# A change to a kernel

A Trainium2 kernel in raw Bass. Each change is traced through the code before it is run; then its result is given, and at the end why.

## The inputs

From the reference program:

~~~python
kernel_name = 'mk_adj_preln_d2_adj_r2_31dd20'
~~~

The reference program's inputs, by name, type and shape:

~~~text
x: float32 [5120, 64]
adj: float32 [5120, 5120]
L0_gnn_W_u: float32 [64, 64]
L0_gnn_diag_u: float32 [2048]
L0_gnn_par_u: float32 [2]
L0_gnn_W_i: float32 [64, 64]
L0_gnn_diag_i: float32 [3072]
L0_gnn_par_i: float32 [2]
L0_gnn_ln_gamma: float32 [64]
L0_gnn_ln_beta: float32 [64]
L1_gnn_weight: float32 [4, 64, 64]
L1_gnn_bias: float32 [64]
~~~

## The kernel

This version passes the check below. Parts that the changes do not touch are left out, as marked.

~~~python
import concourse.bass as bass
from concourse import mybir
from contextlib import ExitStack
F32 = mybir.dt.float32
F32R = mybir.dt.float32r
ALU = mybir.AluOpType
ACT = mybir.ActivationFunctionType
P = 128
N = 5120
D = 64
NT = N // P
NU = 2048
RB = 512
NB = N // RB
TB = RB // P
CW = 256
CR = 1024
CA = N // CR
NJ = N // CW
SA = CA * 4
OCT = 8
NO = NT // OCT
# ... lines 23 to 26 left out
Q_NEXT = 17
HEAD = 4
LEAD = [(8, 8), (9, 9), (7, 7), (8, 9), (7, 9), (7, 8)]
PAIRS = NB // 2
S_B = NJ * SA
S_C = S_B + NB * NB * 4
S_D = S_C + NB * (NB + 1) // 2 * 4
S_END = S_D + NB * (NB + 1) // 2 * 4
def pieces_beside(q):
    first = SA - Q_NEXT
# ... lines 37 to 40 left out
def build(nc, x, adj, W_u, diag_u, par_u, W_i, diag_i, par_i, gamma, beta, weight, bias, out):
    ctx = ExitStack()
    with ctx:
        def sb(name, shape, dt=F32):
            return ctx.enter_context(nc.sbuf_tensor(name, shape, dt))
        def pb(name, shape):
            return ctx.enter_context(nc.psum_tensor(name, shape, F32))
        def sem(name):
            return ctx.enter_context(nc.semaphore(name))
        nat = sb("nat", [P, NB, 2048])
# ... lines 51 to 57 stand in the diff
        rowwise.close()
        hi = sb("hi", [P, 4, RB], F32R)
        lo = sb("lo", [P, 4, RB], F32R)
        phase_a = ExitStack()
        e_hl = phase_a.enter_context(nc.sbuf_tensor("e_hl", [P, NT, P], F32R))
        n_hi = phase_a.enter_context(nc.sbuf_tensor("n_hi", [P, NR, 2 * CW], F32R))
# ... lines 64 to 96 stand in the diff
        xin = outacc
        psT = pb("psT", [P, 4, RB])
        acc = pb("acc", [P, 2, RB])
        fin = pb("fin", [P, 2 * RB])
# ... lines 101 to 107 stand in the diff
        transposed, hi_ready, lo_ready, strip_used = (
            sem("transposed"), sem("hi_ready"), sem("lo_ready"), sem("strip_used"))
        n_hi_ready, n_lo_ready, n_used = sem("n_hi_ready"), sem("n_lo_ready"), sem("n_used")
        t_ready, t_copied, t_row, t_hi, t_split = (sem(n) for n in ("t_ready", "t_copied", "t_row", "t_hi", "t_split"))
        e_hi, e_split = sem("e_hi"), sem("e_split")
        acc_free = sem("acc_free")
# ... lines 114 to 123 stand in the diff
        out_ready, out_sent = sem("out_ready"), sem("out_sent")
        def f32(ap):
# ... lines 126 to 132 stand in the diff
        x_v = x.rearrange("(t p) d -> p t d", p=P)
        def used_before_d(slot):
            return 2 * NB + 1 + min(NB - HEAD, slot + 1)
# ... lines 136 to 138 left out
        def _(sp):
            for o in range(NO):
                tiles = slice(o * OCT, (o + 1) * OCT)
# ... lines 142 to 184 left out
            with sp.Fori(0, PAIRS) as m:
# ... lines 186 to 192 left out
                for j in range(PAIRS):
# ... lines 194 to 196 left out
                    else:
                        with sp.If(m > j - 1):
                            load_b(j, m * RB, m + (used_before_d(slot) + 1), slot)
# ... lines 200 to 225 stand in the diff
            nc.gpsimd.tensor_tensor(r_D[:, :], wk[:, 3, :], wk[:, 3, :], ALU.add).then_inc(consts, 1)
            def n_low(u, slot, m):
                pool.wait_ge(n_hi_ready, u + 1)
                nc.gpsimd.tensor_tensor(n_lo[:, m, :].unsqueeze(1), nat[:, slot, m * 2 * CW:(m + 1) * 2 * CW],
                                        f32(n_hi[:, m, :]).unsqueeze(1), ALU.subtract).then_inc(n_lo_ready, 1)
# ... lines 231 to 240 left out
                    n_low(c * NR + ((NJ - 1) * UA + m), bass.ds(c + CA, 1), m)
            pool.wait_ge(par_in, 16 * 7)
            pool.wait_ge(h0_ready, NO)
# ... lines 244 to 266 stand in the diff
                for b, row in ((0, m * -1 + (NB - 1)), (1, m)):
                    pool.wait_ge(out_ready, m * 2 + (b + 1))
                    pool.dma_start(out[bass.ds(row * RB, RB), :].rearrange("(m p) d -> p m d", p=P),
                                   outacc[:, bass.ds(row * TB, TB), :]).then_inc(out_sent, 16)
            pool.wait_ge(out_sent, 16 * NB)
        @block.scalar
        def _(act):
            act.dma_start(dg_row[0:NU // P, :], diag_u.rearrange("(t p) -> t p", p=P)).then_inc(par_in, 16)
            act.dma_start(dg_row[NU // P:NT, :], diag_i.rearrange("(t p) -> t p", p=P)).then_inc(par_in, 16)
            for n, v in enumerate((par_u, par_i)):
# ... lines 277 to 282 stand in the diff
                nc.scalar.activation(hi[:, k, :], psT[:, k, :], ACT.Copy).then_inc(hi_ready, 1)
            def n_high(u, slot, m, level=None, wait=True):
                if level is not None:
                    act.wait_ge(loaded[slot], level)
# ... lines 287 to 340 left out
                    hi_strip(j * SA + (q + 4), q % 4)
            with act.Fori(0, NJ // 2 - 1) as it:
                block_a(it * 2, 0, it * 16 + 16, it * 16 + 32)
# ... lines 344 to 350 stand in the diff
                    nc.scalar.activation(std[:, 0, b, :], mv[:, 0, b, :, 1], ACT.Sqrt, bias=eps[:, :]).then_inc(std2, 1)
                o = step - 1
                if 0 <= o < NO:
                    act.wait_ge(rs2, o + 1)
# ... lines 355 to 361 stand in the diff
                if 0 <= o < NO:
                    act.wait_ge(x1_ready, o + 1)
                    nc.scalar.activation(std[:, 1, o % 2, :], mv[:, 1, o % 2, :, 1], ACT.Sqrt,
# ... lines 365 to 388 stand in the diff
                    act.wait_ge(fin_ready, row)
                nc.scalar.activation(accS[:, :], acc[:, bank, :], ACT.Copy).then_inc(acc_copied, 1)
# ... lines 391 to 435 stand in the diff
                row_of_strips(base, NB - m, 0, m * 2 + (2 * NB - 1))
                base = act.snap(m * (4 * NB) + (S_D + 4 * NB))
                row_of_strips(base, m + 1, 1, m * 2 + 2 * NB)
# ... lines 439 to 443 left out
        def _(dve):
            link_at = [0]
            def link(ins):
# ... lines 447 to 453 stand in the diff
                for m in range(OCT):
                    last = nc.vector.bn_aggr(mv[:, which, b, m, :], stats[:, which, b, m, :])
                last.then_inc(done, 1)
            def scales(which, b, done):
                link(nc.vector.reciprocal(rs[:, which, b, :], std[:, which, b, :]))
                nc.vector.scalar_tensor_tensor(out=nmr[:, which, b, :], in0=mv[:, which, b, :, 0], scalar=-1.0,
                                               in1=rs[:, which, b, :], op0=ALU.mult, op1=ALU.mult).then_inc(done, 1)
# ... lines 461 to 504 left out
            def lo_strip(s, k):
                dve.wait_ge(hi_ready, s + 1)
                nc.vector.tensor_tensor(lo[:, k, :], psT[:, k, :], f32(hi[:, k, :]), ALU.subtract).then_inc(lo_ready, 1)
# ... lines 508 to 532 left out
                        add_group(j, 2 * (CA - 1) + k // 2, k // 2)
            with dve.Fori(0, NJ // 2 - 1) as it:
                block_a(it * 2, 0)
# ... lines 536 to 549 stand in the diff
                    if o >= 2:
                        dve.wait_ge(hn_ready, o - 1)
# ... lines 552 to 565 stand in the diff
                    if o >= 2:
                        dve.wait_ge(T0_ready, o - 1)
# ... lines 568 to 590 stand in the diff
            def event_c(r):
                rows = bass.ds((NB - 1) * TB - r * TB, TB)
                dve.wait_ge(fin_ready, r + (NB + 1))
                dve.wait_ge(fin_a, NB)
                dve.wait_ge(rows_ready, r + NB)
# ... lines 596 to 605 stand in the diff
                dve.wait_ge(rows_hi, r + (NB + 1))
                nc.vector.tensor_tensor(uw_lo[:, rows, 0:D], t2[:, :, :], f32(uw_hi[:, rows, 0:D]),
                                        ALU.subtract).then_inc(rows_ready, 1)
            def event_d(r, n):
                rows = bass.ds(r * TB, TB)
                dve.wait_ge(fin_ready, n + (2 * NB + 1))
                nc.vector.tensor_tensor(outacc[:, rows, :], fin4[:, :, 0:D], outacc[:, rows, :],
                                        ALU.add).then_inc(out_ready, 1)
            def row_of_strips(base, chunks, event, urgent=False):
                if urgent:
                    event()
                for k in range(4):
                    lo_strip(base + (4 + k), k)
                    if k == 1 and not urgent:
                        event()
                if not isinstance(chunks, int) or chunks > 1:
# ... lines 622 to 632 stand in the diff
            dve.wait_ge(fin_v, NB)
            row_of_strips(S_C + 8, 2, lambda: event_c(0), urgent=True)
            row_of_strips(S_C + 16, 2, lambda: event_c(1))
# ... lines 636 to 647 left out
        def _(pe):
            mm = nc.tensor.matmul
            pe.wait_ge(const_ready, 2)
            def turn(src, o, done):
                for m in range(OCT):
                    last = nc.tensor.transpose(turned(o)[:, m // 4, m % 4 * P:(m % 4 + 1) * P], src[:, m, :],
                                               ident[:, :])
                last.then_inc(done, 1)
            def times(w, o, dst, done):
                for m in range(OCT):
                    last = mm(dst[:, m * D:(m + 1) * D], hT[:, o % 2, m * P:(m + 1) * P], w, start=True, stop=True)
                last.then_inc(done, 1)
# ... lines 660 to 735 left out
                t_product(UA + u, CA, u, slot_used[0] if u == 0 else None)
            with pe.Fori(0, NJ // 2 - 1) as it:
                block_a(it * 2, 0)
# ... lines 739 to 764 stand in the diff
                for m in range(TB):
                    at = m * RB + k * P
                    last = nc.tensor.transpose(psT[:, k, m * P:(m + 1) * P], nat[:, slot, at:at + P], ident[:, :])
# ... lines 768 to 792 stand in the diff
                        transpose_b(ahead, k, level if k == 0 else None)
                def p(k):
                    if ahead is None:
                        pe.wait_ge(lo_ready, strip + (k + 1))
                    leaves = None
                    if k == 3 and ahead is not None:
                        leaves = slot_used[ahead]
                    if k == 0 and prior is not None:
                        leaves = slot_used[prior]
# ... lines 802 to 812 stand in the diff
                    close()
                for k in (2, 3):
                    t(k)
# ... lines 816 to 853 stand in the diff
                    pe.wait_ge(rows_ready, 2 * NB - j)
                of_row = [q for q, c in enumerate(head_c) if c[0] == row]
                chunk("C", j, 1 if row in (NB - 1, NB - 3) else 0, S_C + 4 * n, ahead, level, first=n == of_row[0],
                      last=n == of_row[-1], **head)
            def level_c(j, r):
                return r * 16 + 16 * (2 * NB + 2 - HEAD + min(0, j - (NB - 1 - HEAD)))
            with pe.Fori(HEAD // 2, PAIRS) as q:
                for b in (0, 1):
                    r = q * 2 + b
                    base = pe.snap(r * (r + 1) * 2 + S_C)
                    def more(j, **head):
                        if j < NB - 1:
                            pe.wait_ge(rows_ready, 2 * NB - j)
                        chunk("C", j, 1 - b, base + 4 * (NB - 1 - j), j - 1, level_c(j - 1, r), first=j == NB - 1,
# ... lines 868 to 874 stand in the diff
                        j = NB - 1 - 2 * n - b
                        with pe.If(q == n):
                            diagonal(j)
                        pe.end_ifs()
                        if n < PAIRS - 1:
                            with pe.If(q > n):
                                more(j)
                                more(j - 1)
# ... lines 883 to 900 stand in the diff
                        chunk("D", j, 1, strip, j - 1, level_d(j - 1, m))
                    else:
                        chunk("D", j, 1, strip, NB - 1, level_d(NB - 1, m) + 16, last=True)
                if isinstance(m, int):
                    if m == 0:
                        pe.wait_ge(t2_copied, 2)
                    diagonal(NB - 1 - m)
                    for j in reversed(range(NB - 1 - m)):
                        if m == 0:
                            pe.wait_ge(t2_copied, 2 * (NB - j))
                        more(j)
                    return
                for j in reversed(range(PAIRS + 1, NB - 1)):
                    if j < NB - 2:
                        with pe.If(m < NB - 1 - j):
                            more(j)
                        pe.end_ifs()
                    with pe.If(m == NB - 1 - j):
                        diagonal(j)
                    pe.end_ifs()
                for j in reversed(range(PAIRS + 1)):
                    more(j)
            def short_row(m, base, close):
                def more(j, **head):
                    chunk("D", j, 0, base + 4 * j, NB - 2 - j, level_d(NB - 2 - j, m) + 16, first=j == 0, **head)
                def diagonal(j, **head):
                    end = isinstance(m, int) and m == PAIRS - 1
                    ahead = NB - 2 - j
                    chunk("D", j, 0, base + 4 * j, None if end else ahead, None if end else level_d(ahead, m + 1),
                          last=True, **head)
# ... lines 931 to 940 left out
                for j in range(1, PAIRS - 1):
                    with pe.If(m == j):
                        diagonal(j)
                    pe.end_ifs()
                    if j < PAIRS - 2:
# ... lines 946 to 952 stand in the diff
                short_row(m, pe.snap(m * (4 * NB) + (S_D + 4 * NB)), lambda: close_d(m * 2))
            long_row(PAIRS - 1, S_D + 4 * NB * (PAIRS - 1), lambda: close_d(NB - 3))
# ... lines 955 to 974 left out
~~~

## The check

Each version is built for the chip and then run in the instruction-level simulator with its race detector on. The run must end, and the outputs must be finite and agree with the reference within bounds. A version can fail by a data race, a semaphore race, a deadlock, NaN or inf, wrong values, a read of memory that it has not written, or a refusal by the build. The simulator fills memory that was never written with NaN and refuses most reads of bytes that still belong to an earlier tile. The race detector takes semaphore waits and drains, with what follows from them, as order. Queue order serves between TensorE's matmuls and transposes, except in the row-tile case below; on another engine it does not order a compute instruction's write after an earlier compute instruction's read, whatever the distance. It also counts as data races, when nothing orders them, two engines on one PSUM bank and 32-partition quadrant, reads included; two matmuls from different row tiles of one tiling mode into one bank and quadrant; and two Pool instructions in which different Q7 cores both read or both write the same 16 partitions, the cores being counted from each operand's start partition. A wait on an engine's compute instruction covers its earlier compute instructions. Most reads of SBUF or PSUM bytes last written under another tensor's name are refused, padding included.

## Change 1, to the kernel above

~~~diff
--- before.py
+++ after.py
@@ -51,7 +51,6 @@
         rowwise = ExitStack()
         hT = rowwise.enter_context(nc.sbuf_tensor("hT", [D, 2, OCT * P], F32))
         tmp = rowwise.enter_context(nc.sbuf_tensor("tmp", [P, OCT, D], F32))
-        T0 = rowwise.enter_context(nc.sbuf_tensor("T0", [P, 2, OCT, D], F32))
         stats = rowwise.enter_context(nc.sbuf_tensor("stats", [P, 2, 2, OCT, 6], F32))
         w_ui = rowwise.enter_context(nc.sbuf_tensor("w_ui", [D, 2, D], F32))
         dg_row = rowwise.enter_context(nc.sbuf_tensor("dg_row", [NT, P], F32))
@@ -64,33 +63,49 @@
         n_lo = phase_a.enter_context(nc.sbuf_tensor("n_lo", [P, NR, 2 * CW], F32R))
         tS = phase_a.enter_context(nc.sbuf_tensor("tS", [P, CW], F32))
         phase_a.close()
-        vw_hi = sb("vw_hi", [P, NT, P], F32R)
-        vw_lo = sb("vw_lo", [P, NT, P], F32R)
+        vw = sb("vw", [P, NT, 2 * P], F32R)
+        vw_hi = vw[:, :, 0:P]
+        vw_lo = vw[:, :, P:2 * P]
+        T0_hl = vw[:, :, :].rearrange("p t (e v) -> p t v e", v=2)[:, :, 0, :]
+        (T0h, T1h), (T0l, T1l) = ([v.rearrange("p t (d v) -> p v t d", v=2)[:, n] for n in range(2)]
+                                  for v in (vw_hi, vw_lo))
         outacc = sb("outacc", [P, NT, D])
         part = sb("part", [P, NT, D])
         ident = sb("ident", [P, P])
-        r_sum = sb("r_sum", [P, D])
+        r_sum_0 = sb("r_sum_0", [P, 3 * D])
+        r_sum = r_sum_0[:, 0:D]
         r_B = sb("r_B", [P, 3 * D])
         r_C = sb("r_C", [P, 2 * D])
         r_D = sb("r_D", [P, D])
-        w_0 = sb("w_0", [D, D])
-        wk = sb("wk", [P, 4, D])
+        w_01 = sb("w_01", [P, D])
+        with nc.sbuf_tensor("wk", [P, 4, D], F32) as wk:
+            pass
+        t2 = sb("t2", [P, TB, D])
         vecs = sb("vecs", [P, 3, D])
         par = sb("par", [P, 2, 2])
         pd = sb("pd", [P, NT])
         par_p = sb("par_p", [P, 2])
         eps = sb("eps", [P, 1])
-        tT = sb("tT", [P, 2, 2, P], F32R)
+        with nc.sbuf_tensor("tT", [P, 2, 2, P], F32R) as tT:
+            pass
+        with nc.sbuf_tensor("accX", [P, RB], F32) as accX:
+            pass
+        pairT = sb("pairT", [P, RB])
         accS = sb("accS", [P, RB])
+        pair = sb("pair", [P, TB, P])
         mv = sb("mv", [P, 2, 2, OCT, 2])
         rs = sb("rs", [P, 2, 2, OCT])
         nmr = sb("nmr", [P, 2, 2, OCT])
         std = sb("std", [P, 2, 2, OCT])
-        t2 = sb("t2", [P, TB, D])
         early = ExitStack()
         hacc = early.enter_context(nc.sbuf_tensor("hacc", [P, N], F32))
-        evec = early.enter_context(nc.sbuf_tensor("evec", [P, NT, D], F32))
-        h0 = early.enter_context(nc.sbuf_tensor("h0", [P, NT, D], F32))
+        layer_0 = ExitStack()
+        evec = layer_0.enter_context(nc.sbuf_tensor("evec", [P, NT, D], F32))
+        h0 = layer_0.enter_context(nc.sbuf_tensor("h0", [P, NT, D], F32))
+        layer_0.close()
+        tmp2 = early.enter_context(nc.sbuf_tensor("tmp2", [P, OCT, D], F32))
+        T0 = early.enter_context(nc.sbuf_tensor("T0", [P, 2, OCT, D], F32))
+        stats2 = early.enter_context(nc.sbuf_tensor("stats2", [P, 2, 2, OCT, 6], F32))
         early.close()
         uw_hi = sb("uw_hi", [P, NT, P], F32R)
         uw_lo = sb("uw_lo", [P, NT, P], F32R)
@@ -101,7 +116,7 @@
         loaded = [sem(f"loaded{s}") for s in range(NB)]
         slot_used = [sem(f"slot_used{s}") for s in range(NB)]
         x_in = [sem(f"x_in{o}") for o in range(NO)]
-        par_in, w_in = sem("par_in"), sem("w_in")
+        par_in, w_in, w2_in = sem("par_in"), sem("w_in"), sem("w2_in")
         const_ready, consts = sem("const_ready"), sem("consts")
         pd_t, pd_ready = sem("pd_t"), sem("pd_ready")
         dchain, pchain = sem("dchain"), sem("pchain")
@@ -114,10 +129,11 @@
         mean1, std1, rs1, h0_ready, h0_t, h0_tc, h0_w, e_ready = (sem(n) for n in (
             "mean1", "std1", "rs1", "h0_ready", "h0_t", "h0_tc", "h0_w", "e_ready"))
         xr_ready = sem("xr_ready")
-        h_row, mean2, std2, rs2, hn_ready, x1_ready, std3, rs3, T0_ready, T0_hi, T0_t, T0_tc, T0_w, T0_lo, T0_out = (
+        h_row, mean2, std2, rs2, hn_ready, x1_ready, std3, rs3, T0_ready, T0_hi, T0_lo = (
             sem(n) for n in ("h_row", "mean2", "std2", "rs2", "hn_ready", "x1_ready", "std3", "rs3", "T0_ready",
-                             "T0_hi", "T0_t", "T0_tc", "T0_w", "T0_lo", "T0_out"))
-        uw_zeroed, vw_zeroed = sem("uw_zeroed"), sem("vw_zeroed")
+                             "T0_hi", "T0_lo"))
+        uw_zeroed, biased = sem("uw_zeroed"), sem("biased")
+        x_copied, pair_ready, pair_t, pair_copied = (sem(n) for n in ("x_copied", "pair_ready", "pair_t", "pair_copied"))
         acc_copied, fin_ready, fin_a, fin_v, rows_hi, rows_ready, uw_ready, t2_ready, t2_copied = (sem(n) for n in (
             "acc_copied", "fin_ready", "fin_a", "fin_v", "rows_hi", "rows_ready", "uw_ready", "t2_ready",
             "t2_copied"))
@@ -126,7 +142,10 @@
             return ap.bitcast(F32)
         fin4 = fin[:, :].rearrange("p (m c) -> p m c", m=TB)
         t_rows = fin[:, RB:RB + 2 * D].rearrange("p (j d) -> p j d", j=2)
+        pair_dv = pair[:, :, :].rearrange("p m (v d) -> p m d v", v=2)
         pd_row = fin[:, RB:RB + NT]
+        def h_rows(o):
+            return (fin[:, 0:RB], fin[:, RB:2 * RB], acc[:, 0, :])[o % 3]
         def turned(o):
             return (acc if o % 2 == 0 else psT)[0:D, 0:2, :]
         out_v = out.rearrange("(t p) d -> p t d", p=P)
@@ -200,26 +219,34 @@
                         sp.end_ifs()
         @block.gpsimd
         def _(pool):
+            nc.gpsimd.memset(r_B[:, :], 0.0).then_inc(pchain, 1)
             nc.gpsimd.memset(ident[:, :], 0.0).then_inc(pchain, 1)
             nc.gpsimd.memset(eps[:, :], EPS).then_inc(const_ready, 1)
-            pool.wait_ge(pchain, 1)
+            pool.wait_ge(pchain, 2)
             nc.gpsimd.affine_select(out=ident[:, :], in_=ident[:, :], compare_op=ALU.not_equal, fill=1.0, base=0,
                                     pattern=[[-1, P]], channel_multiplier=1).then_inc(const_ready, 1)
             nc.gpsimd.memset(hacc[:, 0:N // 2], 0.0).then_inc(acc_free, 1)
             nc.gpsimd.memset(hacc[:, N // 2:N], 0.0).then_inc(acc_free, 1)
-            nc.gpsimd.memset(r_B[:, :], 0.0).then_inc(pchain, 1)
             nc.gpsimd.memset(r_C[:, :], 0.0).then_inc(pchain, 1)
+            nc.gpsimd.memset(r_sum_0[:, :], 0.0).then_inc(pchain, 1)
             pool.wait_ge(const_ready, 2)
-            pool.wait_ge(pchain, 3)
+            pool.wait_ge(pchain, 4)
             pool.wait_ge(w_in, 64)
             for h in (slice(0, D), slice(D, P)):
-                nc.gpsimd.tensor_copy(r_sum[h, :], ident[h, h]).then_inc(consts, 1)
-            nc.gpsimd.tensor_copy(r_B[0:D, 0:D], ident[0:D, 0:D]).then_inc(consts, 1)
-            nc.gpsimd.tensor_copy(r_B[D:P, 2 * D:3 * D], ident[D:P, D:P]).then_inc(consts, 1)
+                nc.gpsimd.tensor_copy(r_sum_0[h, 0:D], ident[h, h]).then_inc(consts, 1)
+            pool.wait_ge(consts, 2)
+            halves = ident[:, :].rearrange("p (d v) -> p v d", v=2)
+            nc.gpsimd.tensor_copy(r_B[:, 0:D], halves[:, 0, :]).then_inc(consts, 1)
+            pool.wait_ge(consts, 3)
+            nc.gpsimd.tensor_copy(r_B[:, 2 * D:3 * D], halves[:, 1, :]).then_inc(consts, 1)
+            pool.wait_ge(consts, 4)
             nc.gpsimd.tensor_copy(r_C[D:P, 0:D], ident[D:P, D:P]).then_inc(consts, 1)
-            nc.gpsimd.tensor_tensor(r_B[0:D, D:2 * D], wk[0:D, 1, :], wk[0:D, 3, :], ALU.subtract).then_inc(consts, 1)
-            nc.gpsimd.tensor_tensor(w_0[:, :], wk[0:D, 0, :], wk[0:D, 2, :], ALU.subtract).then_inc(consts, 1)
-            nc.gpsimd.tensor_tensor(r_B[D:P, D:2 * D], wk[D:P, 2, :], wk[D:P, 2, :], ALU.add).then_inc(consts, 1)
+            nc.gpsimd.tensor_tensor(w_01[D:P, :], wk[D:P, 1, :], wk[D:P, 3, :], ALU.subtract).then_inc(consts, 1)
+            nc.gpsimd.tensor_tensor(w_01[0:D, :], wk[0:D, 0, :], wk[0:D, 2, :], ALU.subtract).then_inc(consts, 1)
+            pool.wait_ge(w2_in, 16)
+            pool.wait_ge(consts, 7)
+            nc.gpsimd.tensor_tensor(r_B[:, D:2 * D], r_B[:, D:2 * D], r_B[:, D:2 * D], ALU.add).then_inc(consts, 1)
+            pool.wait_ge(consts, 8)
             nc.gpsimd.tensor_tensor(r_C[D:P, D:2 * D], wk[D:P, 2, :], wk[D:P, 2, :], ALU.add).then_inc(consts, 1)
             nc.gpsimd.tensor_tensor(r_C[0:D, D:2 * D], wk[0:D, 3, :], wk[0:D, 3, :], ALU.add).then_inc(consts, 1)
             pool.wait_ge(consts, 10)
@@ -244,23 +271,29 @@
             for o in range(NO):
                 pool.wait_ge(x_in[o], 16)
             nc.gpsimd.tensor_tensor(part[:, :, :], xin[:, :, :], h0[:, :, :], ALU.add).then_inc(pchain, 1)
-            pool.wait_ge(pchain, 4)
+            pool.wait_ge(pchain, 5)
             nc.gpsimd.tensor_tensor(part[:, :, :], part[:, :, :],
                                     vecs[:, 1:2, :].to_broadcast([P, NT, D]), ALU.add).then_inc(xr_ready, 1)
-            pool.wait_ge(t_row, NJ)
-            nc.gpsimd.memset(f32(vw_hi[:, :, D:P]), 0.0).then_inc(vw_zeroed, 1)
-            nc.gpsimd.memset(f32(vw_lo[:, :, D:P]), 0.0).then_inc(vw_zeroed, 1)
+            pool.wait_ge(T0_ready, NO)
+            nc.gpsimd.tensor_tensor(outacc[:, :, :], outacc[:, :, :],
+                                    vecs[:, 2:3, :].to_broadcast([P, NT, D]), ALU.add).then_inc(biased, 1)
             pool.wait_ge(h_row, NO)
+            pool.wait_ge(T0_hi, NO)
+            pool.wait_ge(T0_lo, NO)
             nc.gpsimd.memset(f32(uw_hi[:, :, 0:D]), 0.0).then_inc(uw_zeroed, 1)
             nc.gpsimd.memset(f32(uw_lo[:, :, 0:D]), 0.0).then_inc(uw_zeroed, 1)
             with pool.Fori(0, NB) as r:
                 pool.wait_ge(rows_ready, r + 1)
                 rows = bass.ds(r * TB, TB)
-                nc.gpsimd.tensor_copy(uw_hi[:, rows, D:P], f32(vw_hi[:, rows, D:P])).then_inc(uw_ready, 1)
-                nc.gpsimd.tensor_copy(uw_lo[:, rows, D:P], f32(vw_lo[:, rows, D:P])).then_inc(uw_ready, 1)
+                nc.gpsimd.tensor_copy(uw_hi[:, rows, D:P], f32(T1h[:, rows, :])).then_inc(uw_ready, 1)
+                nc.gpsimd.tensor_copy(uw_lo[:, rows, D:P], f32(T1l[:, rows, :])).then_inc(uw_ready, 1)
             with pool.Fori(0, NB) as r:
+                rows = bass.ds((NB - 1) * TB - r * TB, TB)
+                nc.gpsimd.tensor_tensor(pair_dv, f32(vw_hi[:, rows, :]), f32(vw_lo[:, rows, :]),
+                                        ALU.add).then_inc(pair_ready, 1)
+                pool.wait_ge(pair_ready, r + 1)
+                pool.wait_ge(pair_t, r + 1)
                 pool.wait_ge(rows_ready, r + NB + 1)
-                rows = bass.ds((NB - 1) * TB - r * TB, TB)
                 nc.gpsimd.tensor_copy(vw_hi[:, rows, 0:D], f32(uw_hi[:, rows, 0:D])).then_inc(t2_copied, 1)
                 nc.gpsimd.tensor_copy(vw_hi[:, rows, D:P], f32(uw_lo[:, rows, 0:D])).then_inc(t2_copied, 1)
             with pool.Fori(0, PAIRS) as m:
@@ -277,6 +310,8 @@
                 act.dma_start(par[:, n, :], v.rearrange("(a n) -> a n", a=1).to_broadcast([P, 2])).then_inc(par_in, 16)
             for n, v in enumerate((gamma, beta, bias)):
                 act.dma_start(vecs[:, n, :], v.rearrange("(a n) -> a n", a=1).to_broadcast([P, D])).then_inc(par_in, 16)
+            act.wait_ge(pchain, 1)
+            act.dma_start(r_B[1:P:2, D:2 * D], weight[2, :, :]).then_inc(w2_in, 16)
             def hi_strip(s, k):
                 act.wait_ge(transposed, s + 1)
                 act.wait_ge(strip_used, s - 3)
@@ -344,7 +379,9 @@
                 block_a(it * 2 + 1, 1, it * 16 + 32, it * 16 + 32)
             block_a(NJ - 2, 0, NJ // 2 * 16, None, ahead=False)
             block_a(NJ - 1, 1, None, None, final=True)
-            for step in range(NO + 5):
+            for k in range(4):
+                hi_strip(S_B + k, k)
+            for step in range(NO + 4):
                 o, b = step, step % 2
                 if o < NO:
                     act.wait_ge(mean2, o + 1)
@@ -355,7 +392,7 @@
                     if o:
                         act.wait_ge(x1_ready, o)
                     for m in range(OCT):
-                        last = nc.scalar.activation(tmp[:, m, :], psT[:, o % 4, m * D:(m + 1) * D], ACT.Identity,
+                        last = nc.scalar.activation(tmp2[:, m, :], h_rows(o)[:, m * D:(m + 1) * D], ACT.Identity,
                                                     bias=nmr[:, 0, o % 2, m:m + 1], scale=rs[:, 0, o % 2, m:m + 1])
                     last.then_inc(hn_ready, 1)
                 o = step - 2
@@ -365,24 +402,21 @@
                                          bias=eps[:, :]).then_inc(std3, 1)
                 o = step - 3
                 if 0 <= o < NO:
+                    tile = (NO - 1 - o) * OCT
                     act.wait_ge(rs3, o + 1)
                     if o >= 2:
-                        act.wait_ge(T0_t, o - 1)
                         act.wait_ge(T0_lo, o - 1)
                     for m in range(OCT):
-                        last = nc.scalar.activation(T0[:, o % 2, m, :], outacc[:, o * OCT + m, :], ACT.Relu,
+                        last = nc.scalar.activation(T0[:, o % 2, m, :], outacc[:, tile + m, :], ACT.Relu,
                                                     bias=nmr[:, 1, o % 2, m:m + 1], scale=rs[:, 1, o % 2, m:m + 1])
                     last.then_inc(T0_ready, 1)
                     act.wait_ge(T0_ready, o + 1)
-                    nc.scalar.activation(vw_hi[:, o * OCT:(o + 1) * OCT, 0:D], T0[:, o % 2, :, :],
+                    nc.scalar.activation(T0h[:, tile:tile + OCT, :], T0[:, o % 2, :, :],
                                          ACT.Copy).then_inc(T0_hi, 1)
                 o = step - 4
                 if 0 <= o < NO:
-                    act.wait_ge(T0_t, o + 1)
-                    if o:
-                        act.wait_ge(T0_w, o)
-                    nc.scalar.activation(hT[:, 0, :], turned(0).rearrange("p a b -> p (a b)"),
-                                         ACT.Copy).then_inc(T0_tc, 1)
+                    for n in range(8):
+                        hi_strip(S_B + 4 + o * 8 + n, n % 4)
             def copy_acc(strips, bank, row):
                 act.wait_ge(strip_used, strips)
                 if row is not None:
@@ -391,45 +425,53 @@
             def event_b(row):
                 rows = bass.ds(row * TB, TB)
                 act.wait_ge(fin_ready, row + 1)
-                nc.scalar.activation(vw_hi[:, rows, D:P], fin4[:, :, 0:D], ACT.Copy).then_inc(rows_hi, 1)
+                nc.scalar.activation(T1h[:, rows, :], fin4[:, :, 0:D], ACT.Copy).then_inc(rows_hi, 1)
                 nc.scalar.activation(part[:, rows, :], fin4[:, :, 2 * D:3 * D], ACT.Copy).then_inc(fin_a, 1)
+            def copy_x(row, strips):
+                act.wait_ge(strip_used, strips)
+                if row is not None:
+                    act.wait_ge(fin_ready, row)
+                nc.scalar.activation(accX[:, :], acc[:, 0, :], ACT.Copy).then_inc(x_copied, 1)
+            def copy_pair(r):
+                act.wait_ge(pair_t, r + 1)
+                nc.scalar.activation(pairT[:, :], fin[:, 0:RB], ACT.Copy).then_inc(pair_copied, 1)
             def event_c(r):
                 rows = bass.ds((NB - 1) * TB - r * TB, TB)
                 act.wait_ge(t2_ready, r + 1)
                 nc.scalar.activation(uw_hi[:, rows, 0:D], t2[:, :, :], ACT.Copy).then_inc(rows_hi, 1)
-            def row_of_strips(base, chunks, bank, done, event=None, urgent=False):
+            def row_of_strips(base, chunks, bank, done, event=None, urgent=False, row=None, pair_of=None):
                 copy_acc(base, bank, done)
-                if event is not None and urgent:
+                if urgent:
+                    copy_pair(pair_of)
                     event()
                 for k in range(4):
                     hi_strip(base + (4 + k), k)
+                    if k == 0 and pair_of is not None and not urgent:
+                        copy_pair(pair_of)
                     if k == 1 and event is not None and not urgent:
                         event()
                 if not isinstance(chunks, int) or chunks > 1:
                     with act.Fori(1, chunks) as c:
+                        if row is not None:
+                            with act.If(c == NB - row):
+                                copy_x(row, base + c * 4)
+                            act.end_ifs()
                         for k in range(4):
                             hi_strip(base + c * 4 + (4 + k), k)
-            for k in range(4):
-                hi_strip(S_B + k, k)
-            with act.Fori(0, NB) as c:
-                for k in range(4):
-                    hi_strip(c * 4 + (S_B + 4 + k), k)
-            row_of_strips(S_B + 4 * NB, NB, 0, None, lambda: event_b(0))
-            with act.Fori(1, PAIRS) as q:
-                for b in (0, 1):
-                    base = act.snap(q * (8 * NB) + (S_B + 4 * NB * b))
-                    row_of_strips(base, NB, 1 - b, q * 2 + (b - 1), lambda: event_b(q * 2 + (b - 1)))
+            row_of_strips(S_B + 4 * NB, NB, 1, None, lambda: event_b(0), row=1)
+            with act.Fori(2, NB) as r:
+                row_of_strips(act.snap(r * (4 * NB) + S_B), NB, 1, r - 1, lambda: event_b(r - 1), row=r)
             row_of_strips(S_C, 2, 1, NB - 1, lambda: event_b(NB - 1))
             act.wait_ge(uw_zeroed, 2)
-            row_of_strips(S_C + 8, 2, 1, NB, lambda: event_c(0), urgent=True)
-            row_of_strips(S_C + 16, 2, 0, NB + 1, lambda: event_c(1))
-            row_of_strips(S_C + 24, 4, 1, NB + 2, lambda: event_c(2))
+            row_of_strips(S_C + 8, 2, 1, NB, lambda: event_c(0), urgent=True, pair_of=0)
+            row_of_strips(S_C + 16, 2, 0, NB + 1, lambda: event_c(1), pair_of=1)
+            row_of_strips(S_C + 24, 4, 1, NB + 2, lambda: event_c(2), pair_of=2)
             with act.Fori(HEAD // 2, PAIRS) as q:
                 for b in (0, 1):
                     r = q * 2 + b
                     base = act.snap(r * (r + 1) * 2 + S_C)
-                    row_of_strips(base, r + 1, b, r + (NB - 1), lambda: event_c(r - 1))
-            row_of_strips(S_D, NB, 0, 2 * NB - 1, lambda: event_c(NB - 1))
+                    row_of_strips(base, r + 1, b, r + (NB - 1), lambda: event_c(r - 1), pair_of=r - 1)
+            row_of_strips(S_D, NB, 0, 2 * NB - 1, lambda: event_c(NB - 1), pair_of=NB - 1)
             row_of_strips(S_D + 4 * NB, 1, 1, 2 * NB)
             with act.Fori(1, PAIRS - 1) as m:
                 base = act.snap(m * (4 * (NB + 1)) + S_D)
@@ -447,7 +489,7 @@
                 link_at[0] += 1
                 ins.then_inc(dchain, 1)
                 dve.wait_ge(dchain, link_at[0])
-            def statistics(src, which, b, done):
+            def statistics(src, which, b, done, stats=stats):
                 for m in range(OCT):
                     last = nc.vector.bn_stats(stats[:, which, b, m, :], src(m))
                 link(last)
@@ -536,14 +578,22 @@
                 block_a(it * 2 + 1, 1)
             block_a(NJ - 2, 0)
             block_a(NJ - 1, 1, final=True)
+            for k in range(4):
+                lo_strip(S_B + k, k)
             dve.wait_ge(xr_ready, 1)
-            for step in range(NO + 6):
+            for step in range(NO + 4):
+                o = step - 4
+                if 0 <= o < NO:
+                    tiles = slice((NO - 1 - o) * OCT, (NO - o) * OCT)
+                    dve.wait_ge(T0_hi, o + 1)
+                    nc.vector.tensor_tensor(T0l[:, tiles, :], T0[:, o % 2, :, :], f32(T0h[:, tiles, :]),
+                                            ALU.subtract).then_inc(T0_lo, 1)
                 o = step
                 if o < NO:
                     dve.wait_ge(h_row, o + 1)
                     if o >= 2:
                         dve.wait_ge(std2, o - 1)
-                    statistics(lambda m: psT[:, o % 4, m * D:(m + 1) * D], 0, o % 2, mean2)
+                    statistics(lambda m: h_rows(o)[:, m * D:(m + 1) * D], 0, o % 2, mean2, stats2)
                 o = step - 1
                 if 0 <= o < NO:
                     dve.wait_ge(std2, o + 1)
@@ -552,14 +602,15 @@
                     scales(0, o % 2, rs2)
                 o = step - 2
                 if 0 <= o < NO:
-                    tiles = slice(o * OCT, (o + 1) * OCT)
+                    tile = (NO - 1 - o) * OCT
+                    tiles = slice(tile, tile + OCT)
                     dve.wait_ge(hn_ready, o + 1)
-                    link(nc.vector.tensor_tensor(tmp[:, :, :], tmp[:, :, :],
+                    link(nc.vector.tensor_tensor(tmp2[:, :, :], tmp2[:, :, :],
                                                  vecs[:, 0:1, :].to_broadcast([P, OCT, D]), ALU.mult))
-                    link(nc.vector.tensor_tensor(outacc[:, tiles, :], tmp[:, :, :], part[:, tiles, :], ALU.add))
+                    link(nc.vector.tensor_tensor(outacc[:, tiles, :], tmp2[:, :, :], part[:, tiles, :], ALU.add))
                     if o >= 2:
                         dve.wait_ge(std3, o - 1)
-                    statistics(lambda m: outacc[:, o * OCT + m, :], 1, o % 2, x1_ready)
+                    statistics(lambda m: outacc[:, tile + m, :], 1, o % 2, x1_ready, stats2)
                 o = step - 3
                 if 0 <= o < NO:
                     dve.wait_ge(std3, o + 1)
@@ -568,23 +619,13 @@
                     scales(1, o % 2, rs3)
                 o = step - 4
                 if 0 <= o < NO:
-                    tiles = slice(o * OCT, (o + 1) * OCT)
-                    dve.wait_ge(T0_hi, o + 1)
-                    nc.vector.tensor_tensor(vw_lo[:, tiles, 0:D], T0[:, o % 2, :, :], f32(vw_hi[:, tiles, 0:D]),
-                                            ALU.subtract).then_inc(T0_lo, 1)
-                    link(nc.vector.tensor_tensor(outacc[:, tiles, :], outacc[:, tiles, :],
-                                                 vecs[:, 2:3, :].to_broadcast([P, OCT, D]), ALU.add))
-                o = step - 5
-                if 0 <= o < NO:
-                    tiles = slice(o * OCT, (o + 1) * OCT)
-                    dve.wait_ge(T0_w, o + 1)
-                    w = fin[:, o % 2 * RB:(o % 2 + 1) * RB].rearrange("p (m d) -> p m d", d=D)
-                    nc.vector.tensor_tensor(outacc[:, tiles, :], w, outacc[:, tiles, :], ALU.add).then_inc(T0_out, 1)
-            dve.wait_ge(T0_out, NO)
+                    for n in range(8):
+                        lo_strip(S_B + 4 + o * 8 + n, n % 4)
+            dve.wait_ge(biased, 1)
             def event_b(row):
                 rows = bass.ds(row * TB, TB)
                 dve.wait_ge(fin_a, row + 1)
-                nc.vector.tensor_tensor(vw_lo[:, rows, D:P], fin4[:, :, 0:D], f32(vw_hi[:, rows, D:P]),
+                nc.vector.tensor_tensor(T1l[:, rows, :], fin4[:, :, 0:D], f32(T1h[:, rows, :]),
                                         ALU.subtract).then_inc(rows_ready, 1)
                 nc.vector.tensor_tensor(outacc[:, rows, :], fin4[:, :, D:2 * D], outacc[:, rows, :],
                                         ALU.add).then_inc(fin_v, 1)
@@ -596,10 +637,10 @@
                 nc.vector.tensor_tensor(t2[:, :, :], fin4[:, :, 0:D], part[:, rows, :], ALU.add).then_inc(dchain, 1)
                 dve.wait_ge(dchain, r * 2 + (link_at[0] + 1))
                 nc.vector.scalar_tensor_tensor(out=t2[:, :, :], in0=t2[:, :, :], scalar=2.0,
-                                               in1=f32(vw_hi[:, rows, 0:D]),
+                                               in1=f32(T0h[:, rows, :]),
                                                op0=ALU.mult, op1=ALU.subtract).then_inc(dchain, 1)
                 dve.wait_ge(dchain, r * 2 + (link_at[0] + 2))
-                nc.vector.tensor_tensor(t2[:, :, :], t2[:, :, :], f32(vw_lo[:, rows, 0:D]),
+                nc.vector.tensor_tensor(t2[:, :, :], t2[:, :, :], f32(T0l[:, rows, :]),
                                         ALU.subtract).then_inc(t2_ready, 1)
                 nc.vector.tensor_tensor(outacc[:, rows, :], fin4[:, :, D:2 * D], outacc[:, rows, :],
                                         ALU.add).then_inc(fin_v, 1)
@@ -622,11 +663,6 @@
                     with dve.Fori(1, chunks) as c:
                         for k in range(4):
                             lo_strip(base + c * 4 + (4 + k), k)
-            for k in range(4):
-                lo_strip(S_B + k, k)
-            with dve.Fori(0, NB) as c:
-                for k in range(4):
-                    lo_strip(c * 4 + (S_B + 4 + k), k)
             with dve.Fori(1, NB) as r:
                 row_of_strips(dve.snap(r * (4 * NB) + S_B), NB, lambda: event_b(r - 1))
             row_of_strips(S_C, 2, lambda: event_b(NB - 1))
@@ -739,26 +775,6 @@
                 block_a(it * 2 + 1, 1)
             block_a(NJ - 2, 0, ahead_two=False)
             block_a(NJ - 1, 1, last_block=True)
-            pe.wait_ge(acc_free, 10 * NJ + 2)
-            for step in range(NO + 4):
-                o = step
-                if o < NO:
-                    if o >= 4:
-                        pe.wait_ge(hn_ready, o - 3)
-                    for m in range(OCT):
-                        last = mm(psT[:, o % 4, m * D:(m + 1) * D], hacc[:, (o * OCT + m) * P:(o * OCT + m + 1) * P],
-                                  r_sum[:, :], start=True, stop=True)
-                    last.then_inc(h_row, 1)
-                o = step - 4
-                if 0 <= o < NO:
-                    pe.wait_ge(T0_ready, o + 1)
-                    if o:
-                        pe.wait_ge(T0_tc, o)
-                    turn(T0[:, o % 2, :, :], 0, T0_t)
-                    pe.wait_ge(T0_tc, o + 1)
-                    if o >= 2:
-                        pe.wait_ge(T0_out, o - 1)
-                    times(w_0[:, :], 0, fin[:, o % 2 * RB:(o % 2 + 1) * RB], T0_w)
             def transpose_b(slot, k, level=None):
                 if level is not None:
                     pe.wait_ge(loaded[slot], level)
@@ -768,25 +784,42 @@
                 last.then_inc(transposed, 1)
             def products(phase, j, k, bank, start, stop, leaves=None):
                 n = TB * j + k
-                if phase == "B":
+                if phase == "BX":
+                    terms = [(T0_hl, hi), (T0_hl, lo)]
+                elif phase == "B":
                     terms = [(vw_hi, hi), (vw_lo, hi), (vw_hi, lo)]
                 elif phase == "C":
                     terms = [(uw_hi, hi), (uw_lo, hi), (uw_hi, lo)]
                 else:
                     terms = [(vw_hi, hi), (vw_hi, lo)]
                 for i, (v, a) in enumerate(terms):
-                    last = mm(acc[:, bank, :], v[:, n, :], a[:, k, :], start=start and i == 0,
+                    last = mm(acc[:, bank, :], v[:, n], a[:, k, :], start=start and i == 0,
                               stop=stop and i == len(terms) - 1)
                     if i == 0 and leaves is not None:
                         last.then_inc(leaves, 1)
                 last.then_inc(strip_used, 1)
-            def finish(row, rhs):
+            def finish(row, rhs, more=None):
                 pe.wait_ge(acc_copied, row + 1)
                 for m in range(TB):
-                    last = mm(fin4[:, m, 0:rhs.shape[1]], accS[:, m * P:(m + 1) * P], rhs[:, :], start=True, stop=True)
+                    tile = slice(m * P, (m + 1) * P)
+                    last = mm(fin4[:, m, 0:rhs.shape[1]], accS[:, tile], rhs[:, :], start=True, stop=more is None)
+                    if more is not None:
+                        last = mm(fin4[:, m, more[0]], more[1][:, tile], more[2][:, :], start=False, stop=True)
                 last.then_inc(fin_ready, 1)
+            def finish_b(r):
+                if isinstance(r, int) and r == 0:
+                    finish(r, r_sum_0)
+                else:
+                    finish(r, r_B, (slice(0, D), accX, r_sum))
+            def turn_pair(r):
+                pe.wait_ge(pair_ready, r + 1)
+                pe.wait_ge(fin_v, r + NB)
+                pe.wait_ge(fin_a, NB)
+                for m in range(TB):
+                    last = nc.tensor.transpose(fin[:, m * P:(m + 1) * P], pair[:, m, :], ident[:, :])
+                last.then_inc(pair_t, 1)
             def chunk(phase, j, bank, strip, ahead, level, first=False, last=False, close=None, urgent=False,
-                      prior=None):
+                      prior=None, pair_of=None):
                 def t(k):
                     if ahead is not None:
                         pe.wait_ge(lo_ready, strip + (k + 1))
@@ -802,11 +835,14 @@
                     products(phase, j, k, bank, first and k == 0, last and k == 3, leaves)
                 t(0)
                 if close is not None and urgent:
+                    turn_pair(pair_of)
                     t(1)
                     close()
                     p(0)
                 else:
                     p(0)
+                    if pair_of is not None:
+                        turn_pair(pair_of)
                     t(1)
                 p(1)
                 if close is not None and not urgent:
@@ -816,38 +852,78 @@
                     p(k)
             def level_b(r):
                 return r * 16 + 16 * (NB + 1)
-            pe.wait_ge(T0_lo, NO)
-            pe.wait_ge(T0_out, NO)
-            pe.wait_ge(T0_hi, NO)
-            pe.wait_ge(vw_zeroed, 2)
+            pe.wait_ge(acc_free, 10 * NJ + 2)
             for k in range(4):
                 transpose_b(NB - 1, k, level_b(0) if k == 0 else None)
-            def row_b(r, b, base, **head):
-                chunk("B", NB - 1, b, base, NB - 2, level_b(r), first=True, **head)
-                for j in reversed(range(1, NB - 1)):
-                    if j == NB - 3 + b and "close" in head:
-                        pe.wait_ge(rows_ready, r)
-                        pe.wait_ge(fin_v, r)
-                    chunk("B", j, b, base + 4 * (NB - 1 - j), j - 1, level_b(r))
-                chunk("B", 0, b, base + 4 * (NB - 1), NB - 1, level_b(r + 1), last=True)
-            row_b(0, 0, S_B, prior=NB - 1)
-            row_b(1, 1, S_B + 4 * NB, close=lambda: finish(0, r_B))
-            with pe.Fori(1, PAIRS) as q:
-                for b in (0, 1):
-                    row_b(q * 2 + b, b, pe.snap(q * (8 * NB) + (S_B + 4 * NB * b)),
-                          close=lambda: finish(q * 2 + (b - 1), r_B))
+            for o in range(NO):
+                if o >= 3:
+                    pe.wait_ge(hn_ready, o - 2)
+                for m in range(OCT):
+                    tile = (NO - 1 - o) * OCT + m
+                    last = mm(h_rows(o)[:, m * D:(m + 1) * D], hacc[:, tile * P:(tile + 1) * P], r_sum[:, :],
+                              start=True, stop=True)
+                last.then_inc(h_row, 1)
+            for n, j in enumerate(reversed(range(NB))):
+                if n % 2 == 0:
+                    pe.wait_ge(T0_hi, n // 2 + 1)
+                    pe.wait_ge(T0_lo, n // 2 + 1)
+                ahead, r = (j - 1, 0) if j else (NB - 1, 1)
+                chunk("BX", j, 1, S_B + 4 * n, ahead, level_b(r), first=n == 0, last=j == 0,
+                      prior=NB - 1 if n == 0 else None)
+            def row_b(r, base, close):
+                def x_chunk(j, last=False, **head):
+                    chunk("BX", j, 0, base + 4 * (NB - 1 - j), j - 1, level_b(r), first=j == NB - 1, last=last, **head)
+                def y_chunk(j, first):
+                    ahead, level = (j - 1, level_b(r)) if j else (NB - 1, level_b(r + 1))
+                    chunk("B", j, 1, base + 4 * (NB - 1 - j), ahead, level, first=first, last=j == 0)
+                def y_first(j):
+                    pe.wait_ge(rows_ready, r)
+                    pe.wait_ge(fin_v, r)
+                    y_chunk(j, True)
+                if isinstance(r, int):
+                    x_chunk(NB - 1, close=close)
+                    for j in reversed(range(r, NB - 1)):
+                        x_chunk(j, last=j == r)
+                    y_first(r - 1)
+                    for j in reversed(range(r - 1)):
+                        y_chunk(j, False)
+                    return
+                for j in reversed(range(NB)):
+                    head = dict(close=close) if j == NB - 1 else {}
+                    if j > 2:
+                        with pe.If(r < j):
+                            x_chunk(j, **head)
+                        pe.end_ifs()
+                    if j > 1:
+                        with pe.If(r == j):
+                            x_chunk(j, last=True, **head)
+                        pe.end_ifs()
+                    if 0 < j < NB - 1:
+                        with pe.If(r == j + 1):
+                            y_first(j)
+                        pe.end_ifs()
+                    if j == 0:
+                        y_chunk(j, False)
+                    elif j < NB - 2:
+                        with pe.If(r > j + 1):
+                            y_chunk(j, False)
+                        pe.end_ifs()
+            row_b(1, S_B + 4 * NB, lambda: finish_b(0))
+            with pe.Fori(2, NB) as r:
+                pe.wait_ge(x_copied, r - 1)
+                row_b(r, pe.snap(r * (4 * NB) + S_B), lambda: finish_b(r - 1))
             def close_c(r):
-                pe.wait_ge(fin_v, r + (NB - 1))
-                pe.wait_ge(fin_a, NB)
-                finish(r + (NB - 1), r_C)
+                pe.wait_ge(pair_copied, r)
+                finish(r + (NB - 1), r_C, (slice(D, 2 * D), pairT, w_01))
+            pe.wait_ge(x_copied, NB - 1)
             for n, (row, j) in enumerate(head_c):
                 slot = NB - 2 - n
                 ahead, level = (slot, 16 * (2 * NB + 1)) if slot >= 0 else (NB - 1, 16 * (2 * NB + 2))
                 head = {}
                 if n == 0:
-                    head = dict(close=lambda: finish(NB - 1, r_B))
+                    head = dict(close=lambda: finish_b(NB - 1))
                 elif n % 2 == 0 and n <= len(LEAD):
-                    head = dict(close=lambda: close_c(n // 2), urgent=n == 2)
+                    head = dict(close=lambda: close_c(n // 2), urgent=n == 2, pair_of=n // 2 - 1)
                 if row == j:
                     pe.wait_ge(uw_ready, 2 * j + 2)
                 else:
@@ -868,7 +944,7 @@
                               **head)
                     def diagonal(j):
                         chunk("C", j, 1 - b, base + 4 * (NB - 1 - j), NB - 1, level_c(NB - 1, r + 1), last=True)
-                    more(NB - 1, close=lambda: close_c(r))
+                    more(NB - 1, close=lambda: close_c(r), pair_of=r - 1)
                     for j in reversed(range(NB - HEAD - b, NB - 1)):
                         more(j)
                     for n in range(HEAD // 2, PAIRS):
@@ -883,18 +959,16 @@
                             pe.end_ifs()
             def level_d(slot, m):
                 return m * 16 + 16 * (used_before_d(slot) + 1)
-            def close_last_c():
-                pe.wait_ge(fin_v, 2 * NB - 1)
-                finish(2 * NB - 1, r_C)
             def close_d(n):
                 if isinstance(n, int) and n == 0:
                     pe.wait_ge(fin_v, 2 * NB)
                 else:
                     pe.wait_ge(out_ready, n)
                 finish(n + 2 * NB, r_D)
-            def long_row(m, top, close):
+            def long_row(m, top, close, **head):
                 def diagonal(j):
-                    chunk("D", j, 1, top + 4 * (NB - 1 - j), j - 1, level_d(j - 1, m), first=True, close=close)
+                    chunk("D", j, 1, top + 4 * (NB - 1 - j), j - 1, level_d(j - 1, m), first=True, close=close,
+                          **head)
                 def more(j):
                     strip = top + 4 * (NB - 1 - j)
                     if j:
@@ -946,7 +1020,7 @@
                         with pe.If(m > j):
                             more(j)
                         pe.end_ifs()
-            long_row(0, S_D, close_last_c)
+            long_row(0, S_D, lambda: close_c(NB), pair_of=NB - 1)
             short_row(0, S_D + 4 * NB, lambda: close_d(0))
             with pe.Fori(1, PAIRS - 1) as m:
                 long_row(m, pe.snap(m * (4 * NB) + S_D), lambda: close_d(m * 2 - 1))
~~~

### Trace

1. The diff, in order.
 - SBUF: `T0` leaves `rowwise`; `vw` replaces two tensors and gains strided views `T0h/T1h/T0l/T1l/T0_hl`; `r_sum_0` and `w_01` are wider; `wk` shares bytes with `t2`, and `tT` and `accX` with `pairT`; `pair` is new; `tmp2`, `T0`, `stats2` lie over `evec`.
 - Semaphores: `T0_t/T0_tc/T0_w/T0_out/vw_zeroed` go; `w2_in, biased, x_copied, pair_ready, pair_t, pair_copied` come. `h_rows` moves to `fin` and `acc` bank 0.
 - Pool: constants reordered, bias add, a pair sum per C row. ACT: a DMA into odd rows of `r_B`, `copy_x`, `copy_pair`, row 0 strips inside the step loop. DVE: `T0l`, row 0 strips.
 - PE: phase "BX", two-term `finish`, `turn_pair`, new `row_b`.

2. Space, in bytes: nat 81920, hi+lo 16384, vw 40960, outacc+part 20480: 159744. ident 512, r_sum_0 768, r_B 768, r_C 512, r_D 256, w_01 256, t2 1024, vecs 768: 164608. par, pd, par_p, eps 188: 164796. pairT, accS, pair 6144: 170940. mv 256, rs/nmr/std 384: 171580. uw 40960: 212540. The Trainium skill's SBUF page gives 224 minus 16 KiB usable, about 208 KiB. About 300 bytes remain; rounding the four tiny tensors to 64 costs 196. It fits.

3. Constants. `pchain`: r_B 1, ident 2, r_C 3, r_sum_0 4, matching `wait_ge(pchain, 4)`; the later `part` add makes 5, matching. `consts`: 2 + 2 + 1 + 2 + 1 + 2 = 10, matching. ACT's `wait_ge(pchain, 1)` is first met by the r_B memset, so the DMA follows the zeros, and `w2_in` 16 precedes the doubling. Do Pool cores meet on the same partitions? Half-height operands at 64 use cores 0-3 and full-height ones core 4 up; waits on `consts` 2, 4, 8 and 10 separate the kinds, and 7 precedes the full r_B add. Whether `wk[D:P, 1]` is loaded lies in omitted lines; `r_D` already reads all of `wk[:, 3]`.

4. Overlays. `tmp2`, `T0`, `stats2` take 6912 bytes of evec's 10240. First writes follow `h_row`, which follows `acc_free` 10*NJ+2, after phase A. `uw_lo` covers them later, behind `T0_hi` and `T0_lo` at NO. `t2` is written long after Pool's reads of `wk`, ordered by `xr_ready`. `pairT` over `accX`: `copy_pair(0)` waits `pair_t` 1, which is behind `finish_b(9)` on the tensor queue. `vw` over phase A buffers: the ACT write to `T0h` follows `h_row`. Closed.

5. Row stage. `h_rows` banks for o=0..4: fin 0, fin 1, acc 0, fin 0, fin 1. o=3 waits `hn_ready` 1 and o=4 waits 2, the earlier users. Tiles run 32..39 first, and chunks n=0,1 (j=9,8) use tiles 39..32 behind `T0_hi` and `T0_lo` 1; n=8,9 wait for 5. Can ACT and DVE block? At ACT step 4 `T0_hi` 2 is issued before strips S_B+4..11; DVE step 4 issues `T0_lo` 1 first. Chunks 0 and 1 supply those strips' transposes. At step 8, chunks 8 and 9 supply S_B+36..43. No cycle. Pool's bias add waits `T0_ready` 5, and DVE waits `biased` before `event_b`.

6. `row_b`. r=1: x 9..1, then y 0 with first and last. r=2: x 9..2, `y_first(1)`, y 0. r=5: x 9..5, `y_first(4)`, y 3..0. r=9: x 9 first and last, `y_first(8)`, y 7..0. Are T1 tiles read before they are written? `y_first` waits `rows_ready` r, so rows 0..r-1 exist. `copy_x` fires at c = NB-row after strip base+4c, precisely the x strips: c=9 for row 1, c=1 for row 9. It waits `fin_ready` row, so the earlier `accX` has been read. Bank 0 restarts behind `x_copied` r-1, and phase C behind `x_copied` 9. Bank 1 restarts behind `acc_copied`. Row 0 uses `r_sum_0`, whose zero columns keep `part` defined.

7. `finish` with `more`: per m, start=True over the columns, then start=False on a subset. The Trainium skill's PSUM page says the first clears bits for the whole bank and quadrants. fin4 m=0,1 share a bank, but m=0 is complete before m=1 begins, so nothing open is lost.

8. Values. Stationary columns 2d+v hold T0 and T1. `halves[:, 0]` picks p=2d and `halves[:, 1]` picks p=2d+1; the odd rows of r_B hold twice weight 2. `T0_hl` holds T0h in columns 0..63 and T0l in 64..127, which become rows of the product, and `r_sum` adds them. `pairT` has T0 in the lower half and T1 in the upper, meeting `w0-w2` and `w1-w3`: the terms removed from `times` and from r_B. Closed.

9. C rows. `turn_pair(r)` waits `fin_v` r+NB, so `event_c(r-1)` has read fin. `close_c(r+1)` waits `pair_copied` r+1 before overwriting bank 0. Pool's iteration r needs iteration r-1, which needs `rows_ready` r+NB, from `event_c(r-1)` in the preceding row. Urgent n=2: ACT copies acc, then pair, with PE already past t(0). Last: `long_row(0)` has pair_of 9 and ACT pair_of NB-1; `t2_copied` 20 is asked only at j=0, after `pair_t` 10. The pair buffer is rewritten only behind `pair_t`. Pool's overwrite of `vw_hi` follows its own `pair_ready` wait and DVE's `rows_ready`.

10. Operands. DMA `r_B[1:P:2, ...]` steps partitions in dim 0, and the one-row rule is for compute engines. `pair_dv` is [P, 4, 64, 2] while its inputs are [P, 4, 128]: equal counts and element order, three free dims. Would the builder demand equal shapes? Other calls reshape to match (`unsqueeze(1)`), which leaves a doubt; the printed lines hold no such check.

11. Forecast: the orders, banks and counts close. The riskiest new access is PE's restart of acc bank 0, closed by `pe.wait_ge(x_copied, r - 1)`. The residual doubts are `pair_dv`'s shape and the few spare bytes. A pass is expected.

Verdict before the run: it passes the check (chance of passing: 73 in 100).

### Result

The version passed the check.

## Why change 1 passed

A near version failed with a data race:

~~~text
RaceCondition: Serialization hazard (Pool instruction with Q7 core 0 reading SBUF partitions 64-79 then Pool instruction with Q7 core 4 reading SBUF partitions 64-79): the earlier instruction is Pool instruction #15 and engine Pool is only synchronized with Pool instructions through #13 when the current instruction issues; two Q7 cores both reading, or both writing, the same 16 SBUF partitions at the same time can corrupt data and hang the Pool engine (seen on trn2 hardware). Make the Pool engine wait for the earlier instruction's completion before it issues the current one.
Earlier instruction:
[cut]
~~~

From that version to this one (the hunks that bear on the fault; one other is left out):

~~~diff
--- before.py
+++ after.py
@@ -235,12 +235,17 @@
             for h in (slice(0, D), slice(D, P)):
                 nc.gpsimd.tensor_copy(r_sum_0[h, 0:D], ident[h, h]).then_inc(consts, 1)
+            pool.wait_ge(consts, 2)
             halves = ident[:, :].rearrange("p (d v) -> p v d", v=2)
             nc.gpsimd.tensor_copy(r_B[:, 0:D], halves[:, 0, :]).then_inc(consts, 1)
+            pool.wait_ge(consts, 3)
             nc.gpsimd.tensor_copy(r_B[:, 2 * D:3 * D], halves[:, 1, :]).then_inc(consts, 1)
+            pool.wait_ge(consts, 4)
             nc.gpsimd.tensor_copy(r_C[D:P, 0:D], ident[D:P, D:P]).then_inc(consts, 1)
             nc.gpsimd.tensor_tensor(w_01[D:P, :], wk[D:P, 1, :], wk[D:P, 3, :], ALU.subtract).then_inc(consts, 1)
             nc.gpsimd.tensor_tensor(w_01[0:D, :], wk[0:D, 0, :], wk[0:D, 2, :], ALU.subtract).then_inc(consts, 1)
             pool.wait_ge(w2_in, 16)
+            pool.wait_ge(consts, 7)
             nc.gpsimd.tensor_tensor(r_B[:, D:2 * D], r_B[:, D:2 * D], r_B[:, D:2 * D], ALU.add).then_inc(consts, 1)
+            pool.wait_ge(consts, 8)
             nc.gpsimd.tensor_tensor(r_C[D:P, D:2 * D], wk[D:P, 2, :], wk[D:P, 2, :], ALU.add).then_inc(consts, 1)
             nc.gpsimd.tensor_tensor(r_C[0:D, D:2 * D], wk[0:D, 3, :], wk[0:D, 3, :], ALU.add).then_inc(consts, 1)
~~~

The Pool constants are where this could most easily have broken. The change makes the identity copies into `r_B` full height, `halves[:, 0, :]` and `halves[:, 1, :]`, and doubles `r_B[:, D:2 * D]` at full height, beside half-height work starting at `D`. Q7 cores count from the operand's start partition: core 0 of `ident[D:P, D:P]` takes partitions 64-79, and so does core 4 of a full-height operand. Pool queue order does not separate them; a completion wait does.

In the passing version `pool.wait_ge(consts, 2)` precedes the first full-height copy, 4 precedes the return to half height, 7 precedes the doubling and 8 follows it. The near version lacks these waits and 3. Its message names core 0 then core 4 reading 64-79; the pair is likely the `r_sum_0[h, 0:D]` copy with h = `slice(D, P)` and the first `halves` copy. Wait 3 sits between two full-height copies, whose cores agree.

Before the change, the printed constant copies and adds between the memset wait and `pool.wait_ge(consts, 10)` were all half height. The rule comes from the message; the Trainium skill's GPSIMD page says consecutive Pool instructions are no barrier between cores.

On a chip. No chip run of this version is shown, and a pass in the simulator leaves that open.

The trace in hindsight. The forecast was right. Step 3 decided it: it asked whether Pool cores meet on the same partitions, and closed that with the waits on `consts` 2, 4, 7, 8 and 10. The recounts hold: 212540 bytes used in step 2, ten `consts` increments and `pchain` 5 in step 3, 6912 bytes in step 4, strips S_B+36..43 in step 5. The result settles step 10's doubt over the shape of `pair_dv` and step 11's doubt over the spare bytes. Step 3 left the load of `wk[D:P, 1]` to omitted lines. No second fault was named.

To carry over. When a change mixes full-height Pool compute instructions with ones starting at partition 64, check for a completion wait at each switch where two cores would read, or write, the same 16 partitions.
